# Multi-scale linear attention block followed by softmax non-local attention, four images

A Trainium2 kernel in raw Bass, and a series of changes to it. Each change is traced through the code, then its result is given.

The kernel processes four images one after another, and while image b is in its later phases the compute engines already work on the projections and depthwise convolution of image b + 1. Outside the setup and the softmax part, PE computes the matmuls and transposes into PSUM banks handed out as numbered slots: the A slots (`a_full`, `a_free`) go to ACT and the D slots (`d_full`, `d_free`) go mostly to DVE. The 5x5 depthwise convolution is split: DVE runs 100 taps per image that accumulate in `acc` (PSUM banks 6 and 7), while ACT makes 50 scaled products per image that Pool adds with 48 adds. Channel statistics come from DVE, the reciprocal square root from Pool in `rstd`, and the softmax part uses row maxima from DVE and `ACT.Exp` on ACT. Counting semaphores carry all ordering between engines, with thresholds computed from the image index and fixed per-image totals.

## The inputs

The reference program's inputs, by name, type and shape:

~~~text
x: float32 [4, 256, 32, 32]
L0_conv_wq: float32 [256, 256]
L0_conv_wk: float32 [256, 256]
L0_conv_wv: float32 [256, 256]
L0_conv_dw_kernel: float32 [768, 1, 5, 5]
L0_conv_pw_kernel: float32 [768, 8, 1, 1]
L0_conv_proj_kernel: float32 [256, 512, 1, 1]
L0_conv_bn_gamma: float32 [256]
L0_conv_bn_beta: float32 [256]
L0_conv_bn_mean: float32 [256]
L0_conv_bn_var: float32 [256]
L1_conv_f_w: float32 [256, 256]
L1_conv_f_b: float32 [256]
L1_conv_g_w: float32 [256, 256]
L1_conv_g_b: float32 [256]
L1_conv_h_w: float32 [256, 256]
L1_conv_h_b: float32 [256]
L1_conv_o_w: float32 [256, 256]
L1_conv_o_b: float32 [256]
~~~

## The kernel

This version passes the check below.

~~~python
from contextlib import ExitStack
import numpy as np
import concourse.bass as bass
from concourse import mybir
ALU = mybir.AluOpType
ACT = mybir.ActivationFunctionType
AX = mybir.AxisListType
F32 = mybir.dt.float32
F32R = mybir.dt.float32r
P = 128
B = 4
C = 256
SIDE = 32
N = SIDE * SIDE
CK = C // P
HALF = N // 2
NB = N // P
D = 8
HEADS = C // D
HPT = P // D
TILES = 3 * CK
TAPS = 5
PAD = TAPS // 2
ROW = SIDE + PAD
IMG = (SIDE + 2 * PAD) * ROW + PAD
IMG += -IMG % 4
KV0 = PAD * ROW
RB = -(-SIDE * ROW // P)
SCW = P + 1
SDW = P + HPT
ATT_EPS = 1e-15
BN_EPS = 1e-5
NORM_EPS = 1e-5
NTAPS = TAPS * TAPS
DVE_TILES = (2, 3, 0, 1)
POOL_TILES = (4, 5)
KV_TILES = (2, 4, 5, 3)
Q_TILES = (0, 1)
DVE_TAPS = len(DVE_TILES) * NTAPS
KV_TAPS = DVE_TAPS - len(Q_TILES) * NTAPS
PRODUCTS = len(POOL_TILES) * NTAPS
POOL_ADDS = PRODUCTS - len(POOL_TILES)
RSTD_AT = 21
CARRY = 18
TAPS_VALUES = 10
PRODUCTS_VALUES = 5
A_BANKS = 4
D_BANKS = 2
A_RAWKV, A_RAWQ, A_KVT, A_PWQ, A_PWKV, A_TR, A_HT = 2 * len(KV_TILES), 2 * len(Q_TILES), RB, 2 * CK, NB, 2 * CK, NB // 2
D_SC, D_OUT, D_PROJ, D_FG = 1, NB, 2 * CK, 4 * CK
A_FIRST = A_RAWKV + A_KVT + A_RAWQ + A_TR
A_BODY = A_FIRST + A_PWQ + A_PWKV + A_TR + A_HT
D_FIRST = D_SC + D_OUT
D_BODY = 2 * D_FIRST + D_PROJ + D_FG
def conv_seq_kernel(nc, x, wqkv, dw, pw, proj, bn, fgw, hw, ow, l1b, masks, out):
    with ExitStack() as ctx:
        def sb(name, shape, dt=F32):
            return ctx.enter_context(nc.sbuf_tensor(name, shape, dt))
        def sem(name):
            return ctx.enter_context(nc.semaphore(name))
        x_in = sb("x_in", [P, CK, N])
        hi = sb("hi", [P, CK, N], F32R)
        lo = sb("lo", [P, CK, N], F32R)
        raw = sb("raw", [P, TILES, IMG])
        conv = sb("conv", [P, TILES, N])
        qp = sb("qp", [P, CK, N])
        prod = sb("prod", [P, 2, N])
        kv = sb("kv", [P, RB * C + NB * C])
        vt = sb("vt", [P, RB, CK, SCW + 1])
        sd = sb("sd", [P, CK, SDW])
        oc = sb("oc", [P, 4, N])
        x1 = sb("x1", [P, CK, N])
        f_hi = sb("f_hi", [P, CK, N], F32R)
        f_lo = sb("f_lo", [P, CK, N], F32R)
        g_hi = sb("g_hi", [P, CK, N], F32R)
        g_lo = sb("g_lo", [P, CK, N], F32R)
        wqkv_hi = sb("wqkv_hi", [P, CK, TILES * P], F32R)
        wqkv_lo = sb("wqkv_lo", [P, CK, TILES * P], F32R)
        fg_hi = sb("fg_hi", [P, 2, CK, C], F32R)
        fg_lo = sb("fg_lo", [P, 2, CK, C], F32R)
        pw_sb = sb("pw_sb", [P, TILES, P])
        proj_sb = sb("proj_sb", [P, 2 * CK, C])
        dw_sb = sb("dw_sb", [P, TILES, NTAPS])
        oh_w = sb("oh_w", [P, CK, C])
        mask_sb = sb("mask_sb", [P, 2 * P + HPT])
        bn_sb = sb("bn_sb", [P, 4, CK])
        l1b_sb = sb("l1b_sb", [P, 4, CK])
        small = sb("small", [P, 12, 8])
        ident = mask_sb[:, 0:P]
        mask_blk = mask_sb[:, P:2 * P]
        mask_head = mask_sb[:, 2 * P:2 * P + HPT]
        kt = kv[:, 0:RB * C].rearrange("p (j c) -> p j c", c=C)
        ot = kv[:, RB * C:].rearrange("p (j c) -> p j c", c=C)
        pt = kv[:, 0:NB * HALF].rearrange("p (j q) -> p j q", q=HALF)
        ht = oc[:, 2:4, :].rearrange("p a (j c) -> p (a j) c", c=C)
        nf = qp[:, :, :]
        raw_img = raw[:, :, 0:(SIDE + 2 * PAD) * ROW].rearrange("p t (y x) -> p t y x", x=ROW)
        wqkv_st = conv[:, 0:2, :].rearrange("p a n -> p (a n)")[:, 0:CK * TILES * P].rearrange(
            "p (k m) -> p k m", k=CK)
        fg_st = conv[:, 2, :].rearrange("p (w k m) -> p w k m", w=2, k=CK)
        hw_st = conv[:, 3, 0:CK * C].rearrange("p (k m) -> p k m", k=CK)
        ow_st = conv[:, 3, CK * C:].rearrange("p (k m) -> p k m", k=CK)
        gamma, beta, mean, var = (bn_sb[:, i, :] for i in range(4))
        f_b, g_b, h_b, o_b = (l1b_sb[:, i, :] for i in range(4))
        bn_ve, bn_scale, bn_shift, minus_half, oh_b = (small[:, i, 0:CK] for i in range(5))
        neg_max, row_sum, row_rcp = (small[:, i, :] for i in (5, 6, 7))
        stat_ve, stat_rstd = (small[:, i, 0:CK] for i in (8, 9))
        bn_tmp = small[:, 10, 0:CK]
        stats = sb("stats", [P, CK, 2, 6])
        mv = sb("mv", [P, CK, 2])
        den = sb("den", [P, 2, CK * HPT])
        ps = ctx.enter_context(nc.psum_tensor("ps", [P, 8, 512], F32))
        acc = ps[:, 6:8, :].rearrange("p a n -> p (a n)").rearrange("p (y x) -> p y x", x=SIDE)
        w_loaded = sem("w_loaded")
        x_loaded = sem("x_loaded")
        res_loaded = sem("res_loaded")
        stored = sem("stored")
        prep_act = sem("prep_act")
        prep_dve = sem("prep_dve")
        prep_pe = sem("prep_pe")
        prep_pool = sem("prep_pool")
        hi_ready = sem("hi_ready")
        lo_ready = sem("lo_ready")
        a_full = sem("a_full")
        a_free = sem("a_free")
        d_full = sem("d_full")
        d_free = sem("d_free")
        conv_dve = sem("conv_dve")
        prod_ready = sem("prod_ready")
        conv_pool = sem("conv_pool")
        dve_step = sem("dve_step")
        res_biased = sem("res_biased")
        var_ready = sem("var_ready")
        rstd_ready = sem("rstd_ready")
        norm_ready = sem("norm_ready")
        norm_hi = sem("norm_hi")
        norm_lo = sem("norm_lo")
        fg_hi_ready = sem("fg_hi_ready")
        e_full = sem("e_full")
        max_ready = sem("max_ready")
        exp_done = sem("exp_done")
        rcp_ready = sem("rcp_ready")
        p_ready = sem("p_ready")
        t_full = sem("t_full")
        t_free = sem("t_free")
        pv_full = sem("pv_full")
        pv_free = sem("pv_free")
        STEPS_OUT = 2 * NB
        STEPS_BODY = 2 * STEPS_OUT + 2 * CK
        PREP_STEPS = 4
        def a_base(b):
            return A_FIRST + A_BODY * b
        def d_base(b):
            return D_FIRST + D_BODY * b
        def a_offsets(with_next):
            o, at = {}, 0
            for name, n in (("pwkv", A_PWKV), ("raw_kv", A_RAWKV * with_next), ("kvt", A_KVT * with_next),
                            ("pwq", A_PWQ), ("raw_q", A_RAWQ * with_next), ("tr_pw", A_TR), ("tr_raw", A_TR * with_next), ("ht", A_HT)):
                o[name] = at
                at += n
            return o
        def d_offsets(with_next):
            o, at = {}, 0
            for name, n in (("sc_pw", D_SC), ("out_pw", D_OUT), ("sc_raw", D_SC * with_next),
                            ("out_raw", D_OUT * with_next), ("proj", D_PROJ), ("fg", D_FG)):
                o[name] = at
                at += n
            return o
        FIRST_A = {"raw_kv": 0, "kvt": A_RAWKV, "raw_q": A_RAWKV + A_KVT, "tr_raw": A_RAWKV + A_KVT + A_RAWQ}
        FIRST_D = {"sc_raw": 0, "out_raw": D_SC}
        def a_bank(slot):
            return ps[:, slot % A_BANKS, :]
        def d_bank(slot):
            return ps[:, 4 + slot % D_BANKS, :]
        def tap_view(t, i):
            o = i // TAPS * ROW + i % TAPS
            return raw[:, t, o:o + SIDE * ROW].rearrange("p (y x) -> p y x", x=ROW)[:, :, 0:SIDE]
        block = ctx.enter_context(nc.Block())
        @block.sync
        def _(sp):
            def load_x(b):
                sp.dma_start(x_in[:], x[b]).then_inc(x_loaded, 16)
            def load_residual(b):
                sp.dma_start(x1[:], x[b]).then_inc(res_loaded, 16)
            def body(b, with_next, with_second):
                if with_second:
                    sp.wait_ge(lo_ready, 2 * (b + 2))
                    load_x(b + 2)
                for q in range(2):
                    cols = slice(q * HALF, (q + 1) * HALF)
                    sp.wait_ge(pv_free, 4 * b + 2 * (q + 1))
                    sp.dma_start(out[b][:, :, cols], x1[:, :, cols]).then_inc(stored, 16)
                sp.wait_ge(stored, 32 * (b + 1))
                if with_next:
                    load_residual(b + 1)
            sp.dma_start(wqkv_st, wqkv).then_inc(w_loaded, 16)
            load_x(0)
            sp.dma_start(mask_sb[:], masks).then_inc(w_loaded, 16)
            sp.dma_start(dw_sb[:], dw).then_inc(w_loaded, 16)
            sp.dma_start(bn_sb[:], bn).then_inc(w_loaded, 16)
            sp.dma_start(l1b_sb[:], l1b).then_inc(w_loaded, 16)
            sp.dma_start(fg_st, fgw).then_inc(w_loaded, 16)
            sp.dma_start(hw_st, hw).then_inc(w_loaded, 16)
            sp.dma_start(ow_st, ow).then_inc(w_loaded, 16)
            sp.dma_start(pw_sb[:], pw).then_inc(w_loaded, 16)
            sp.dma_start(proj_sb[:], proj).then_inc(w_loaded, 16)
            load_residual(0)
            sp.wait_ge(lo_ready, 2)
            load_x(1)
            with sp.Fori(0, B - 2) as b:
                body(b, True, True)
            body(B - 2, True, False)
            body(B - 1, False, False)
        @block.tensor
        def _(pe):
            def wait_slot(free, count, banks):
                if not isinstance(count, int) or count >= banks:
                    pe.wait_ge(free, count - banks + 1)
            def split_product(dst, terms):
                n = 3 * len(terms)
                k = 0
                for lh, ll, rh, rl in terms:
                    for l, r in ((lh, rh), (lh, rl), (ll, rh)):
                        mm = pe.matmul(dst, l, r, start=(k == 0), stop=(k == n - 1))
                        k += 1
                return mm
            def raw_qkv(b, base, slot, tiles):
                for u in range(2 * len(tiles)):
                    t, h = tiles[u // 2], u % 2
                    if u < 2:
                        pe.wait_ge(lo_ready, 2 * b + h + 1)
                    wait_slot(a_free, base + u, A_BANKS)
                    cols = slice(h * HALF, (h + 1) * HALF)
                    split_product(a_bank(slot + u), [
                        (wqkv_hi[:, k, t * P:(t + 1) * P], wqkv_lo[:, k, t * P:(t + 1) * P],
                         hi[:, k, cols], lo[:, k, cols]) for k in range(CK)]).then_inc(a_full, 1)
            def kv_transposes(b, base, slot, raw_done):
                pe.wait_ge(a_free, raw_done)
                for j in range(A_KVT):
                    wait_slot(a_free, base + j, A_BANKS)
                    n = min(P, IMG - KV0 - j * P)
                    for t in range(CK, TILES):
                        c0 = (t - CK) * P
                        mm = pe.transpose(a_bank(slot + j)[0:n, c0:c0 + P],
                                          raw[:, t, KV0 + j * P:KV0 + j * P + n], ident)
                    mm.then_inc(a_full, 1)
            def scores(base, slot, kv_done, blocks):
                pe.wait_ge(a_free, kv_done)
                wait_slot(d_free, base, D_BANKS)
                dst = d_bank(slot)
                for h in range(CK):
                    for j in range(blocks):
                        mm = pe.matmul(dst[:, h * C:h * C + SCW], kt[:, j, h * P:(h + 1) * P],
                                       vt[:, j, h, 0:SCW], start=(j == 0), stop=(j == blocks - 1))
                mm.then_inc(d_full, 1)
            def outputs(base, slot, q_done):
                pe.wait_ge(d_free, base)
                pe.wait_ge(a_free, q_done)
                for j in range(D_OUT):
                    wait_slot(d_free, base + j, D_BANKS)
                    dst = d_bank(slot + j)
                    for h in range(CK):
                        mm = pe.matmul(dst[:, h * SDW:(h + 1) * SDW], qp[:, h, j * P:(j + 1) * P],
                                       sd[:, h, :], start=True, stop=True)
                    mm.then_inc(d_full, 1)
            def out_transposes(base, slot, out_done):
                for u in range(A_TR):
                    t, h = u // 2, u % 2
                    pe.wait_ge(d_free, out_done)
                    wait_slot(a_free, base + u, A_BANKS)
                    for i in range(4):
                        mm = pe.transpose(a_bank(slot + u)[:, i * P:(i + 1) * P],
                                          ot[:, 4 * h + i, t * P:(t + 1) * P], ident)
                    mm.then_inc(a_full, 1)
            def energy(b, i):
                if i >= 2:
                    pe.wait_ge(exp_done, 8 * b + i - 1)
                q = slice(i * P, (i + 1) * P)
                pair = 2 * (i % 2)
                steps = [(f_hi[:, k, q], g) for k in range(CK) for g in (g_hi, g_lo)]
                steps += [(f_lo[:, k, q], g_hi) for k in range(CK)]
                for s, (lhs, g) in enumerate(steps):
                    k = (s // 2) if s < 2 * CK else s - 2 * CK
                    for h in range(2):
                        mm = pe.matmul(ps[:, pair + h, :], lhs, g[:, k, h * HALF:(h + 1) * HALF],
                                       start=(s == 0), stop=(s == len(steps) - 1))
                mm.then_inc(e_full, 1)
            def p_transposes(b, i):
                pe.wait_ge(p_ready, 8 * b + i + 1)
                for u in range(2):
                    if i > 0:
                        pe.wait_ge(t_free, 16 * b + 2 * (i - 1) + u + 1)
                    if i == NB // 2:
                        pe.wait_ge(pv_free, 4 * b + u + 1)
                    for j in range(4):
                        key = (4 * u + j) * P
                        mm = pe.transpose(ps[:, 4 + u, j * P:(j + 1) * P], qp[:, i % 2, key:key + P], ident)
                    mm.then_inc(t_full, 1)
            def values(b, q):
                pe.wait_ge(t_free, 16 * b + 8 * (q + 1))
                for c in range(CK):
                    for j in range(NB):
                        mm = pe.matmul(ps[:, 4 + c, :], ht[:, j, c * P:(c + 1) * P], pt[:, j, :],
                                       start=(j == 0), stop=(j == NB - 1))
                    mm.then_inc(pv_full, 1)
            def body(b, with_next):
                ao, do = a_offsets(with_next), d_offsets(with_next)
                a0, d0 = a_base(b), d_base(b)
                pe.wait_ge(conv_dve, DVE_TAPS * b + KV_TAPS)
                pe.wait_ge(conv_pool, POOL_ADDS * (b + 1))
                for j in range(A_PWKV):
                    u = ao["pwkv"] + j
                    wait_slot(a_free, a0 + u, A_BANKS)
                    for t in range(CK, TILES):
                        c0 = (t - CK) * P
                        mm = pe.matmul(a_bank(u)[:, c0:c0 + P], conv[:, t, j * P:(j + 1) * P], pw_sb[:, t, :],
                                       start=True, stop=True)
                    mm.then_inc(a_full, 1)
                if with_next:
                    raw_qkv(b + 1, a0 + ao["raw_kv"], ao["raw_kv"], KV_TILES)
                scores(d0, 0, a0 + ao["pwkv"] + A_PWKV, NB)
                if with_next:
                    kv_transposes(b + 1, a0 + ao["kvt"], ao["kvt"], a0 + ao["kvt"])
                pe.wait_ge(conv_dve, DVE_TAPS * (b + 1))
                for i in range(A_PWQ):
                    t, h = i // 2, i % 2
                    u = ao["pwq"] + i
                    wait_slot(a_free, a0 + u, A_BANKS)
                    pe.matmul(a_bank(u), pw_sb[:, t, :], conv[:, t, h * HALF:(h + 1) * HALF],
                              start=True, stop=True).then_inc(a_full, 1)
                outputs(d0 + do["out_pw"], do["out_pw"], a0 + ao["pwq"] + A_PWQ)
                if with_next:
                    raw_qkv(b + 1, a0 + ao["raw_q"], ao["raw_q"], Q_TILES)
                    scores(d0 + do["sc_raw"], do["sc_raw"], a0 + ao["kvt"] + A_KVT, RB)
                out_transposes(a0 + ao["tr_pw"], ao["tr_pw"], d0 + do["out_pw"] + D_OUT)
                if with_next:
                    outputs(d0 + do["out_raw"], do["out_raw"], a0 + ao["raw_q"] + A_RAWQ)
                pe.wait_ge(a_free, a0 + ao["tr_pw"] + A_TR)
                for u in range(D_PROJ):
                    c, h = u // 2, u % 2
                    s = do["proj"] + u
                    wait_slot(d_free, d0 + s, D_BANKS)
                    for k in range(2 * CK):
                        mm = pe.matmul(d_bank(s), proj_sb[:, k, c * P:(c + 1) * P],
                                       oc[:, k, h * HALF:(h + 1) * HALF], start=(k == 0), stop=(k == 2 * CK - 1))
                    mm.then_inc(d_full, 1)
                if with_next:
                    out_transposes(a0 + ao["tr_raw"], ao["tr_raw"], d0 + do["out_raw"] + D_OUT)
                pe.wait_ge(d_free, d0 + do["proj"] + D_PROJ)
                for u in range(A_HT):
                    s = ao["ht"] + u
                    wait_slot(a_free, a0 + s, A_BANKS)
                    for i in range(2):
                        n = slice((2 * u + i) * P, (2 * u + i + 1) * P)
                        for k in range(CK):
                            mm = pe.matmul(a_bank(s)[:, i * C:(i + 1) * C], x1[:, k, n], oh_w[:, k, :],
                                           start=(k == 0), stop=(k == CK - 1))
                    mm.then_inc(a_full, 1)
                pe.wait_ge(norm_lo, CK * (b + 1))
                for u in range(D_FG):
                    w, c, h = u // 4, (u // 2) % 2, u % 2
                    s = do["fg"] + u
                    wait_slot(d_free, d0 + s, D_BANKS)
                    cols, m = slice(h * HALF, (h + 1) * HALF), slice(c * P, (c + 1) * P)
                    split_product(d_bank(s), [(fg_hi[:, w, k, m], fg_lo[:, w, k, m], hi[:, k, cols], lo[:, k, cols])
                                              for k in range(CK)]).then_inc(d_full, 1)
                pe.wait_ge(a_free, a0 + ao["ht"] + A_HT)
                pe.wait_ge(d_free, d0 + do["fg"] + D_FG)
                for i in range(NB + 2):
                    if i < NB:
                        energy(b, i)
                    if i == NB // 2 + 2:
                        values(b, 0)
                    if i >= 2:
                        p_transposes(b, i - 2)
                values(b, 1)
                if with_next:
                    pe.wait_ge(exp_done, 8 * (b + 1))
                    pe.wait_ge(pv_free, 4 * (b + 1))
            pe.wait_ge(w_loaded, 16 * 10)
            for m in range(CK):
                for k in range(CK):
                    mm = pe.matmul(ps[:, 6, m * C:(m + 1) * C], hw_st[:, k, m * P:(m + 1) * P], ow_st[:, k, :],
                                   start=(k == 0), stop=(k == CK - 1))
            mm.then_inc(prep_pe, 1)
            for m in range(CK):
                for k in range(CK):
                    mm = pe.matmul(ps[:, 7, m:m + 1], ow_st[:, k, m * P:(m + 1) * P], h_b[:, k:k + 1],
                                   start=(k == 0), stop=(k == CK - 1))
            mm.then_inc(prep_pe, 1)
            pe.wait_ge(prep_dve, 2)
            raw_qkv(0, 0, 0, KV_TILES)
            kv_transposes(0, FIRST_A["kvt"], FIRST_A["kvt"], A_RAWKV)
            raw_qkv(0, FIRST_A["raw_q"], FIRST_A["raw_q"], Q_TILES)
            scores(FIRST_D["sc_raw"], 0, FIRST_A["kvt"] + A_KVT, RB)
            outputs(FIRST_D["out_raw"], FIRST_D["out_raw"], FIRST_A["raw_q"] + A_RAWQ)
            out_transposes(FIRST_A["tr_raw"], FIRST_A["tr_raw"], D_FIRST)
            pe.wait_ge(a_free, A_FIRST)
            with pe.Fori(0, B - 1) as b:
                body(b, True)
            body(B - 1, False)
        @block.scalar
        def _(act):
            def split_x(b):
                act.wait_ge(x_loaded, 16 * (b + 1))
                for h in range(2):
                    cols = slice(h * HALF, (h + 1) * HALF)
                    act.activation(hi[:, :, cols], x_in[:, :, cols], ACT.Copy).then_inc(hi_ready, 1)
            def raw_qkv(base, slot, tiles, products):
                for u in range(2 * len(tiles)):
                    t, h = tiles[u // 2], u % 2
                    act.wait_ge(a_full, base + u + 1)
                    src = a_bank(slot + u)
                    if t < CK:
                        act.activation(qp[:, t, h * HALF:(h + 1) * HALF], src, ACT.Relu)
                    y0 = PAD + h * SIDE // 2
                    act.copy(raw_img[:, t, y0:y0 + SIDE // 2, PAD:PAD + SIDE],
                             src.rearrange("p (y x) -> p y x", x=SIDE)).then_inc(a_free, 1)
                    products(u)
            def conv_products(b, images, used, first, last):
                for n in range(first, min(last, PRODUCTS)):
                    t, i = POOL_TILES[n % 2], n // 2
                    m = n - len(POOL_TILES)
                    if n == 0:
                        act.wait_ge(a_free, images)
                        if used is not None:
                            act.wait_ge(a_full, used)
                    if m >= 2:
                        act.wait_ge(conv_pool, POOL_ADDS * b + m - 1)
                    dst = conv[:, t, :] if i == 0 else prod[:, m % 2, :]
                    act.activation(dst.rearrange("p (y x) -> p y x", x=SIDE), tap_view(t, i), ACT.Copy,
                                   scale=dw_sb[:, t, i:i + 1]).then_inc(prod_ready, 1)
            def keys_values(base, slot, units, used, products):
                if used is not None:
                    act.wait_ge(d_full, used)
                for j in range(units):
                    act.wait_ge(a_full, base + j + 1)
                    src = a_bank(slot + j)
                    act.activation(kt[:, j, :], src[:, 0:C], ACT.Relu)
                    act.copy(vt[:, j, :, 0:P], src[:, C:2 * C].rearrange("p (h d) -> p h d", h=CK)).then_inc(a_free, 1)
                    products(j)
            def out_transposes(base, slot, o0, products):
                for u in range(A_TR):
                    t, h = u // 2, u % 2
                    act.wait_ge(a_full, base + u + 1)
                    act.copy(oc[:, o0 + t, h * HALF:(h + 1) * HALF], a_bank(slot + u)).then_inc(a_free, 1)
                    products(u)
            def none(u):
                pass
            def body(b, with_next):
                ao, do = a_offsets(with_next), d_offsets(with_next)
                a0, d0 = a_base(b), d_base(b)
                done = [0]
                def products(n):
                    if with_next:
                        conv_products(b + 1, a0 + ao["kvt"], a0 + ao["raw_kv"], done[0], done[0] + n)
                        done[0] += n
                def every(k):
                    return lambda u: products(1) if u % k == k - 1 else None
                if with_next:
                    split_x(b + 1)
                keys_values(a0 + ao["pwkv"], ao["pwkv"], A_PWKV, None, none)
                if with_next:
                    act.wait_ge(conv_dve, DVE_TAPS * b + KV_TAPS)
                    act.wait_ge(conv_pool, POOL_ADDS * (b + 1))
                    raw_qkv(a0 + ao["raw_kv"], ao["raw_kv"], KV_TILES, none)
                    products(2)
                    keys_values(a0 + ao["kvt"], ao["kvt"], A_KVT, d0 + do["sc_pw"] + D_SC, every(2))
                for i in range(A_PWQ):
                    t, h = i // 2, i % 2
                    u = ao["pwq"] + i
                    act.wait_ge(a_full, a0 + u + 1)
                    act.activation(qp[:, t, h * HALF:(h + 1) * HALF], a_bank(u), ACT.Relu).then_inc(a_free, 1)
                act.wait_ge(res_loaded, 16 * (b + 1))
                for k in range(CK):
                    mm = act.activation(x1[:, k, :], x1[:, k, :], ACT.Identity, bias=bn_shift[:, k:k + 1])
                mm.then_inc(res_biased, 1)
                if with_next:
                    products(2)
                    act.wait_ge(conv_dve, DVE_TAPS * (b + 1))
                    raw_qkv(a0 + ao["raw_q"], ao["raw_q"], Q_TILES, every(1))
                out_transposes(a0 + ao["tr_pw"], ao["tr_pw"], CK, every(2))
                products(8)
                if with_next:
                    act.wait_ge(d_full, d0 + do["proj"] + D_PROJ)
                    out_transposes(a0 + ao["tr_raw"], ao["tr_raw"], 0, every(1))
                for u in range(A_HT):
                    s = ao["ht"] + u
                    act.wait_ge(a_full, a0 + s + 1)
                    act.copy(ht[:, 2 * u:2 * u + 2, :],
                             a_bank(s).rearrange("p (i c) -> p i c", i=2)).then_inc(a_free, 1)
                    if u % 2:
                        products(1)
                for c in range(CK):
                    act.wait_ge(norm_ready, CK * b + c + 1)
                    act.activation(hi[:, c, :], nf[:, c, :], ACT.Copy).then_inc(norm_hi, 1)
                for u in range(D_FG):
                    w, c, h = u // 4, (u // 2) % 2, u % 2
                    act.wait_ge(d_full, d0 + do["fg"] + u + 1)
                    act.activation((f_hi, g_hi)[w][:, c, h * HALF:(h + 1) * HALF], d_bank(do["fg"] + u),
                                   ACT.Identity, bias=(f_b, g_b)[w][:, c:c + 1]).then_inc(fg_hi_ready, 1)
                    if u % 4 == 3:
                        products(1)
                def exps(i):
                    act.wait_ge(max_ready, 8 * b + i + 1)
                    if i >= 2:
                        act.wait_ge(t_full, 16 * b + 2 * (i - 2) + 2)
                    pair = 2 * (i % 2)
                    act.activation(qp[:, i % 2, :], ps[:, pair:pair + 2, :].rearrange("p a n -> p (a n)"), ACT.Exp,
                                   bias=neg_max[:, i:i + 1], accum_out=row_sum[:, i:i + 1]).then_inc(exp_done, 1)
                def normalise(i):
                    act.wait_ge(exp_done, 8 * b + i + 1)
                    act.wait_ge(rcp_ready, 8 * b + i + 1)
                    act.mul(qp[:, i % 2, :], qp[:, i % 2, :], row_rcp[:, i:i + 1]).then_inc(p_ready, 1)
                def transposed(i):
                    for u in range(2):
                        act.wait_ge(t_full, 16 * b + 2 * i + u + 1)
                        if i == NB // 2 and u == 0:
                            act.wait_ge(pv_full, 4 * b + 2)
                        q = (i % 4) * P
                        act.copy(pt[:, 4 * u:4 * u + 4, q:q + P],
                                 ps[:, 4 + u, :].rearrange("p (j q) -> p j q", j=4)).then_inc(t_free, 1)
                for i in range(NB + 2):
                    if i == NB // 2 + 2:
                        products(PRODUCTS_VALUES)
                    if i < NB:
                        exps(i)
                        products(i % 2)
                    if 1 <= i <= NB:
                        normalise(i - 1)
                    if i >= 2:
                        transposed(i - 2)
                    products(1)
                products(PRODUCTS)
            act.wait_ge(w_loaded, 160)
            act.activation(wqkv_hi[:], wqkv_st, ACT.Copy).then_inc(prep_act, 1)
            act.activation(fg_hi[:], fg_st, ACT.Copy).then_inc(prep_act, 1)
            split_x(0)
            act.wait_ge(prep_pe, 1)
            act.copy(oh_w[:], ps[:, 6, :].rearrange("p (k m) -> p k m", k=CK)).then_inc(prep_act, 1)
            act.wait_ge(prep_pool, 1)
            raw_qkv(0, 0, KV_TILES, none)
            act.wait_ge(prep_dve, 2)
            conv_products(0, A_RAWKV, None, 0, 2)
            done = [2]
            def products(u):
                conv_products(0, None, None, done[0], done[0] + 1)
                done[0] += 1
            keys_values(FIRST_A["kvt"], FIRST_A["kvt"], A_KVT, None, products)
            raw_qkv(FIRST_A["raw_q"], FIRST_A["raw_q"], Q_TILES, products)
            out_transposes(FIRST_A["tr_raw"], FIRST_A["tr_raw"], 0, products)
            conv_products(0, None, None, done[0], PRODUCTS)
            act.wait_ge(prep_dve, 3)
            with act.Fori(0, B - 1) as b:
                body(b, True)
            body(B - 1, False)
        @block.vector
        def _(dve):
            def tap(dst, t, i):
                w = dw_sb[:, t, i:i + 1]
                if i == 0:
                    return dve.tensor_scalar(dst, tap_view(t, i), w, None, ALU.mult)
                return dve.scalar_tensor_tensor(dst, tap_view(t, i), w, acc, ALU.mult, ALU.add)
            def conv_taps(b, kv0, q0, used, first, last):
                for n in range(first, min(last, DVE_TAPS)):
                    t, i = DVE_TILES[n // NTAPS], n % NTAPS
                    if i == 0:
                        made = q0 + 2 * (Q_TILES.index(t) + 1) if t in Q_TILES else kv0 + 2 * (KV_TILES.index(t) + 1)
                        dve.wait_ge(a_free, made)
                    if n > 0 or not isinstance(b, int):
                        dve.wait_ge(conv_dve, DVE_TAPS * b + n)
                    if i == NTAPS - 1 and used is not None:
                        dve.wait_ge(a_full, used[t in Q_TILES])
                    final = conv[:, t, :].rearrange("p (y x) -> p y x", x=SIDE)
                    tap(final if i == NTAPS - 1 else acc, t, i).then_inc(conv_dve, 1)
                return last
            def split_x(b):
                for h in range(2):
                    dve.wait_ge(hi_ready, 2 * b + h + 1)
                    cols = slice(h * HALF, (h + 1) * HALF)
                    dve.tensor_tensor(lo[:, :, cols], x_in[:, :, cols], hi[:, :, cols].bitcast(F32),
                                      ALU.subtract).then_inc(lo_ready, 1)
            def scores(base, slot):
                dve.wait_ge(d_full, base + 1)
                src = d_bank(slot)
                for h in range(CK):
                    num0, den0 = (HPT, 0) if h == 0 else (0, P)
                    dve.tensor_tensor(sd[:, h, num0:num0 + P], src[:, h * C:h * C + P], mask_blk, ALU.mult)
                    op = dve.tensor_scalar(sd[:, h, den0:den0 + HPT], mask_head, src[:, h * C + P:h * C + P + 1], None,
                                           ALU.mult)
                op.then_inc(d_free, 1)
            def outputs(base, slot, steps, ot_used, taps):
                for j in range(D_OUT):
                    dve.wait_ge(d_full, base + j + 1)
                    if j == 0 and ot_used is not None:
                        dve.wait_ge(a_full, ot_used)
                    src = d_bank(slot + j)
                    dn = den[:, j % 2, :]
                    dve.tensor_scalar(dn.rearrange("p (h g) -> p h g", h=CK),
                                      head_dens(src), ATT_EPS, None, ALU.add).then_inc(dve_step, 1)
                    taps(1)
                    dve.wait_ge(dve_step, steps + 2 * j + 1)
                    dve.reciprocal(dn, dn).then_inc(dve_step, 1)
                    taps(1)
                    dve.wait_ge(dve_step, steps + 2 * j + 2)
                    dve.tensor_tensor(ot[:, j, :].rearrange("p (g d) -> p g d", d=D),
                                      src[:, HPT:HPT + C].rearrange("p (g d) -> p g d", d=D),
                                      dn.unsqueeze(2).to_broadcast([P, CK * HPT, D]), ALU.mult).then_inc(d_free, 1)
            def body(b, with_next):
                ao, do = a_offsets(with_next), d_offsets(with_next)
                a0, d0 = a_base(b), d_base(b)
                s0 = PREP_STEPS + STEPS_OUT + STEPS_BODY * b
                done = [0]
                def taps(n):
                    if with_next:
                        last = min(done[0] + n, DVE_TAPS - CARRY)
                        conv_taps(b + 1, a0 + ao["raw_kv"], a0 + ao["raw_q"],
                                  (a0 + ao["raw_kv"], a0 + ao["pwq"] + A_PWQ), done[0], last)
                        done[0] = last
                if with_next:
                    split_x(b + 1)
                conv_taps(b, None, None, (a0, a0), DVE_TAPS - CARRY, DVE_TAPS)
                scores(d0, 0)
                taps(6)
                outputs(d0 + do["out_pw"], do["out_pw"], s0, None, lambda n: None)
                if with_next:
                    taps(8)
                    scores(d0 + do["sc_raw"], do["sc_raw"])
                    taps(2)
                    outputs(d0 + do["out_raw"], do["out_raw"], s0 + STEPS_OUT,
                            a0 + ao["tr_pw"] + A_TR, lambda n: None)
                    taps(3)
                st = s0 + (2 if with_next else 1) * STEPS_OUT
                dve.wait_ge(res_biased, b + 1)
                def statistics(c):
                    dve.wait_ge(d_free, d0 + do["proj"] + 2 * (c + 1))
                    for h in range(2):
                        op = dve.bn_stats(stats[:, c, h, :], x1[:, c, h * HALF:(h + 1) * HALF])
                    op.then_inc(dve_step, 1)
                    dve.wait_ge(dve_step, st + 2 * c + 1)
                    taps(1)
                    dve.bn_aggr(mv[:, c, :], stats[:, c, :, :]).then_inc(dve_step, 1)
                    dve.wait_ge(dve_step, st + 2 * c + 2)
                    dve.tensor_scalar(stat_ve[:, c:c + 1], mv[:, c, 1:2], NORM_EPS, None, ALU.add).then_inc(var_ready, 1)
                def normalise(c):
                    dve.wait_ge(rstd_ready, CK * b + c + 1)
                    dve.tensor_scalar(nf[:, c, :], x1[:, c, :], mv[:, c, 0:1], stat_rstd[:, c:c + 1],
                                      ALU.subtract, ALU.mult).then_inc(norm_ready, 1)
                for u in range(D_PROJ):
                    c, h = u // 2, u % 2
                    cols = slice(h * HALF, (h + 1) * HALF)
                    dve.wait_ge(d_full, d0 + do["proj"] + u + 1)
                    dve.scalar_tensor_tensor(x1[:, c, cols], d_bank(do["proj"] + u), bn_scale[:, c:c + 1],
                                             x1[:, c, cols], ALU.mult, ALU.add).then_inc(d_free, 1)
                    if u != 3:
                        taps(2)
                    if u == 2:
                        statistics(0)
                statistics(1)
                normalise(0)
                taps(1)
                normalise(1)
                for c in range(CK):
                    dve.wait_ge(norm_hi, CK * b + c + 1)
                    dve.wait_ge(norm_ready, CK * b + c + 1)
                    dve.tensor_tensor(lo[:, c, :], nf[:, c, :], hi[:, c, :].bitcast(F32),
                                      ALU.subtract).then_inc(norm_lo, 1)
                for u in range(D_FG):
                    w, c, h = u // 4, (u // 2) % 2, u % 2
                    cols = slice(h * HALF, (h + 1) * HALF)
                    dve.wait_ge(fg_hi_ready, 8 * b + u + 1)
                    dve.scalar_tensor_tensor((f_lo, g_lo)[w][:, c, cols], d_bank(do["fg"] + u),
                                             (f_b, g_b)[w][:, c:c + 1], (f_hi, g_hi)[w][:, c, cols].bitcast(F32),
                                             ALU.add, ALU.subtract).then_inc(d_free, 1)
                    taps(1)
                def final(q, taps_between):
                    cols = slice(q * HALF, (q + 1) * HALF)
                    for c in range(CK):
                        if c == 1:
                            taps(taps_between)
                        dve.wait_ge(pv_full, 4 * b + 2 * q + c + 1)
                        dve.scalar_tensor_tensor(x1[:, c, cols], ps[:, 4 + c, :], oh_b[:, c:c + 1], x1[:, c, cols],
                                                 ALU.add, ALU.add).then_inc(pv_free, 1)
                for i in range(NB + 1):
                    if i < NB:
                        dve.wait_ge(e_full, 8 * b + i + 1)
                        pair = 2 * (i % 2)
                        dve.tensor_reduce(neg_max[:, i:i + 1], ps[:, pair:pair + 2, :].rearrange("p a n -> p (a n)"),
                                          AX.X, ALU.max, negate=True).then_inc(max_ready, 1)
                    if i >= 1:
                        dve.wait_ge(exp_done, 8 * b + i)
                        dve.reciprocal(row_rcp[:, i - 1:i], row_sum[:, i - 1:i]).then_inc(rcp_ready, 1)
                        taps(2 + i % 2 if i != NB // 2 + 2 else TAPS_VALUES)
                    if i == NB // 2 + 2:
                        final(0, 0)
                taps(8)
                final(1, 5)
                taps(DVE_TAPS)
            def head_dens(src):
                groups = src[:, 0:CK * SDW].rearrange("p (c g) -> p c g", g=HPT)
                return groups[:, 0:CK * SDW // HPT:CK * SDW // HPT - 1, :]
            dve.memset(vt[:, :, :, P:SCW + 1], 1.0)
            dve.memset(sd[:], 0.0)
            dve.memset(minus_half, -0.5).then_inc(prep_dve, 1)
            dve.wait_ge(w_loaded, 160)
            dve.wait_ge(prep_act, 2)
            dve.tensor_tensor(wqkv_lo[:], wqkv_st, wqkv_hi[:].bitcast(F32), ALU.subtract)
            dve.tensor_tensor(fg_lo[:], fg_st, fg_hi[:].bitcast(F32), ALU.subtract).then_inc(prep_dve, 1)
            split_x(0)
            dve.tensor_scalar(bn_ve, var, BN_EPS, None, ALU.add).then_inc(dve_step, 1)
            dve.wait_ge(prep_pool, 2)
            dve.tensor_tensor(bn_scale, bn_tmp, gamma, ALU.mult).then_inc(dve_step, 1)
            dve.wait_ge(dve_step, 2)
            dve.tensor_tensor(bn_tmp, bn_scale, mean, ALU.mult).then_inc(dve_step, 1)
            dve.wait_ge(dve_step, 3)
            dve.tensor_tensor(bn_shift, beta, bn_tmp, ALU.subtract).then_inc(prep_dve, 1)
            dve.wait_ge(prep_pe, 2)
            dve.tensor_tensor(oh_b, ps[:, 7, 0:CK], o_b, ALU.add).then_inc(dve_step, 1)
            dve.wait_ge(dve_step, 4)
            dve.wait_ge(prep_act, 3)
            conv_taps(0, 0, FIRST_A["raw_q"], None, 0, 12)
            scores(FIRST_D["sc_raw"], 0)
            outputs(FIRST_D["out_raw"], FIRST_D["out_raw"], PREP_STEPS, None, lambda n: None)
            conv_taps(0, 0, FIRST_A["raw_q"], None, 12, DVE_TAPS - CARRY)
            with dve.Fori(0, B - 1) as b:
                body(b, True)
            body(B - 1, False)
        @block.gpsimd
        def _(pool):
            def rstd(b, c):
                pool.wait_ge(var_ready, CK * b + c + 1)
                pool.tensor_tensor(stat_rstd[:, c:c + 1], stat_ve[:, c:c + 1], minus_half[:, c:c + 1],
                                   ALU.pow).then_inc(rstd_ready, 1)
            def conv_adds(b, first, last):
                for m in range(first, last):
                    t = POOL_TILES[m % 2]
                    pool.wait_ge(prod_ready, PRODUCTS * b + m + len(POOL_TILES) + 1)
                    if m >= 2:
                        pool.wait_ge(conv_pool, POOL_ADDS * b + m - 1)
                    pool.tensor_tensor(conv[:, t, :], conv[:, t, :], prod[:, m % 2, :], ALU.add).then_inc(conv_pool, 1)
            pool.memset(raw[:], 0.0).then_inc(prep_pool, 1)
            pool.wait_ge(dve_step, 1)
            pool.tensor_tensor(bn_tmp, bn_ve, minus_half, ALU.pow).then_inc(prep_pool, 1)
            conv_adds(0, 0, POOL_ADDS)
            with pool.Fori(0, B - 1) as b:
                conv_adds(b + 1, 0, RSTD_AT)
                rstd(b, 0)
                conv_adds(b + 1, RSTD_AT, RSTD_AT + 1)
                rstd(b, 1)
                conv_adds(b + 1, RSTD_AT + 1, POOL_ADDS)
            rstd(B - 1, 0)
            rstd(B - 1, 1)
def _partitioned(a, rows):
    return np.ascontiguousarray(np.moveaxis(a.reshape(rows, P, *a.shape[1:]), 0, 1))
def kernel(x, L0_conv_wq, L0_conv_wk, L0_conv_wv, L0_conv_dw_kernel, L0_conv_pw_kernel, L0_conv_proj_kernel,
           L0_conv_bn_gamma, L0_conv_bn_beta, L0_conv_bn_mean, L0_conv_bn_var, L1_conv_f_w, L1_conv_f_b,
           L1_conv_g_w, L1_conv_g_b, L1_conv_h_w, L1_conv_h_b, L1_conv_o_w, L1_conv_o_b):
    import concourse.bacc as bacc
    from concourse.bass_utils import run_bass_kernel_spmd
    a = np.asarray
    kind, head, d = np.meshgrid(np.arange(3), np.arange(HEADS), np.arange(D), indexing="ij")
    order = (3 * D * head + D * kind + d).reshape(-1)
    wqkv = np.concatenate([a(L0_conv_wq), a(L0_conv_wk), a(L0_conv_wv)], 0)[order]
    dw = a(L0_conv_dw_kernel).reshape(3 * C, NTAPS)[order]
    pw = a(L0_conv_pw_kernel).reshape(3 * C, D)[order]
    pw_bd = np.zeros((P, TILES, P), pw.dtype)
    for oc_ in range(P):
        g = oc_ // D * D
        pw_bd[g:g + D, :, oc_] = pw.reshape(TILES, P, D)[:, oc_, :].T
    masks = np.concatenate([np.eye(P), np.kron(np.eye(HPT), np.ones((D, D))), np.kron(np.eye(HPT), np.ones((D, 1)))],
                           1).astype(np.float32)
    arrays = {
        "x_dram": np.ascontiguousarray(a(x).reshape(B, CK, P, N).transpose(0, 2, 1, 3)),
        "wqkv_dram": _partitioned(np.ascontiguousarray(wqkv.T), CK),
        "dw_dram": _partitioned(dw, TILES),
        "pw_dram": pw_bd,
        "proj_dram": _partitioned(np.ascontiguousarray(a(L0_conv_proj_kernel).reshape(C, 2 * C).T), 2 * CK),
        "bn_dram": np.ascontiguousarray(np.stack([a(v).reshape(CK, P).T for v in (
            L0_conv_bn_gamma, L0_conv_bn_beta, L0_conv_bn_mean, L0_conv_bn_var)], 1)),
        "fg_dram": np.ascontiguousarray(np.stack([_partitioned(np.ascontiguousarray(a(w).T), CK) for w in (
            L1_conv_f_w, L1_conv_g_w)], 1)),
        "hw_dram": _partitioned(a(L1_conv_h_w), CK),
        "ow_dram": _partitioned(np.ascontiguousarray(a(L1_conv_o_w).T), CK),
        "l1b_dram": np.ascontiguousarray(np.stack([a(v).reshape(CK, P).T for v in (
            L1_conv_f_b, L1_conv_g_b, L1_conv_h_b, L1_conv_o_b)], 1)),
        "masks_dram": masks,
    }
    nc = bacc.Bacc("TRN2", target_bir_lowering=False, num_devices=1)
    ins = [nc.dram_tensor(n, v.shape, mybir.dt.from_np(v.dtype), kind="ExternalInput").ap() for n, v in arrays.items()]
    out = nc.dram_tensor("out_dram", (B, P, CK, N), F32, kind="ExternalOutput").ap()
    x_ap, wqkv_ap, dw_ap, pw_ap, proj_ap, bn_ap, fg_ap, hw_ap, ow_ap, l1b_ap, masks_ap = ins
    conv_seq_kernel(nc, x_ap, wqkv_ap, dw_ap, pw_ap, proj_ap, bn_ap, fg_ap, hw_ap, ow_ap, l1b_ap, masks_ap, out)
    r = run_bass_kernel_spmd(nc, [arrays], core_ids=[0])
    got = r.results[0]["out_dram"]
    return np.ascontiguousarray(got.transpose(0, 2, 1, 3)).reshape(B, C, SIDE, SIDE)
~~~

## The check

Each version is built for the chip and then run in the instruction-level simulator with its race detector on. The run must end, and the outputs must be finite and agree with the reference within bounds. A version can fail by a data race (a PSUM bank conflict among them), a semaphore race, a deadlock, NaN or inf, wrong values, a read of memory that it has not written, or a refusal by the build. The simulator fills memory that was never written with NaN and refuses most reads of bytes that still belong to an earlier tile.

## Change 1, to the kernel above

~~~diff
--- before.py
+++ after.py
@@ -480,7 +480,7 @@
                     act.wait_ge(conv_dve, DVE_TAPS * (b + 1))
                     raw_qkv(a0 + ao["raw_q"], ao["raw_q"], Q_TILES, every(1))
                 out_transposes(a0 + ao["tr_pw"], ao["tr_pw"], CK, every(2))
-                products(8)
+                products(2)
                 if with_next:
                     act.wait_ge(d_full, d0 + do["proj"] + D_PROJ)
                     out_transposes(a0 + ao["tr_raw"], ao["tr_raw"], 0, every(1))
@@ -629,7 +629,6 @@
                     taps(2)
                     outputs(d0 + do["out_raw"], do["out_raw"], s0 + STEPS_OUT,
                             a0 + ao["tr_pw"] + A_TR, lambda n: None)
-                    taps(3)
                 st = s0 + (2 if with_next else 1) * STEPS_OUT
                 dve.wait_ge(res_biased, b + 1)
                 def statistics(c):
@@ -653,7 +652,7 @@
                     dve.scalar_tensor_tensor(x1[:, c, cols], d_bank(do["proj"] + u), bn_scale[:, c:c + 1],
                                              x1[:, c, cols], ALU.mult, ALU.add).then_inc(d_free, 1)
                     if u != 3:
-                        taps(2)
+                        taps(1)
                     if u == 2:
                         statistics(0)
                 statistics(1)
@@ -672,12 +671,9 @@
                     dve.scalar_tensor_tensor((f_lo, g_lo)[w][:, c, cols], d_bank(do["fg"] + u),
                                              (f_b, g_b)[w][:, c:c + 1], (f_hi, g_hi)[w][:, c, cols].bitcast(F32),
                                              ALU.add, ALU.subtract).then_inc(d_free, 1)
-                    taps(1)
-                def final(q, taps_between):
+                def final(q):
                     cols = slice(q * HALF, (q + 1) * HALF)
                     for c in range(CK):
-                        if c == 1:
-                            taps(taps_between)
                         dve.wait_ge(pv_full, 4 * b + 2 * q + c + 1)
                         dve.scalar_tensor_tensor(x1[:, c, cols], ps[:, 4 + c, :], oh_b[:, c:c + 1], x1[:, c, cols],
                                                  ALU.add, ALU.add).then_inc(pv_free, 1)
@@ -690,11 +686,11 @@
                     if i >= 1:
                         dve.wait_ge(exp_done, 8 * b + i)
                         dve.reciprocal(row_rcp[:, i - 1:i], row_sum[:, i - 1:i]).then_inc(rcp_ready, 1)
-                        taps(2 + i % 2 if i != NB // 2 + 2 else TAPS_VALUES)
+                        taps(2 if i != NB // 2 + 2 else TAPS_VALUES)
                     if i == NB // 2 + 2:
-                        final(0, 0)
+                        final(0)
                 taps(8)
-                final(1, 5)
+                final(1)
                 taps(DVE_TAPS)
             def head_dens(src):
                 groups = src[:, 0:CK * SDW].rearrange("p (c g) -> p c g", g=HPT)
~~~

The change cuts `products(8)` to `products(2)` on the scalar engine and removes or shrinks several `taps` calls on the vector engine, leaving `RSTD_AT` and `CARRY` as they were. Two things are to be checked: whether the products issued before the `norm_ready` wait cover the adds Pool makes before each `rstd`, and whether `taps` still reaches `DVE_TAPS - CARRY` by the end of `body`.

In the scalar `body` the products of the next image, ahead of `act.wait_ge(norm_ready, CK * b + c + 1)`, are `products(2)` (2), the `kvt` pass with `every(2)` over 9 units (4), `products(2)` (2), `raw_q` with `every(1)` (4), `tr_pw` with `every(2)` (2), the shortened `products(2)` (2), `tr_raw` (4) and the `A_HT` loop (2). That sums to 22. Pool runs `conv_adds(b + 1, 0, RSTD_AT)` before `rstd(b, 0)`. Add `m` needs `m` + 3 products of its image, so the last one, `m` = 20, needs 23 and stops one short.

The circle closes on the first trip. ACT waits for `norm_ready`, which DVE raises in `normalise(0)` behind its wait for `rstd_ready`. Pool raises `rstd_ready` in `rstd(b, 0)`, behind add 20. Add 20 needs the 23rd product, which stands after ACT's wait.

As for the taps, each call is capped at `DVE_TAPS - CARRY` = 82 and `taps(DVE_TAPS)` ends `body`, so the count itself closes. DVE is held in `normalise(0)` and never gets there.

Verdict: it deadlocks.

Result: the version deadlocked.

~~~text
DeadlockException: Deadlock detected!
simulate(): machine quiescent with 7 timeline(s) still parked — deadlock:
  Core 0: DVE waits for PL, PL waits for ACT, ACT waits for DVE.
  The program has branches, so an instruction said to be still to come may never run.
  Core 0: DVE is stuck at I-3285 (TensorScalarPtr, kernel.py:646): rstd_ready (Sem120) is 0 and must be >= 1. PL I-4125 (TensorTensor, kernel.py:728) would add 1, but comes 3 instructions after I-4117, where PL is stuck; 3 more instructions would add to it.
  Core 0: PL is stuck at I-4117 (RegisterAlu, just before kernel.py:736): prod_ready (Sem115) is 72 and must be >= 73. ACT I-1939 (Activation, kernel.py:431) adds 1 on each pass of its loop, and ACT is stuck in that loop at I-2165; 49 more instructions would add to it.
[cut]
~~~

## Change 2, to the kernel above

~~~diff
--- before.py
+++ after.py
@@ -40,8 +40,8 @@
 KV_TAPS = DVE_TAPS - len(Q_TILES) * NTAPS
 PRODUCTS = len(POOL_TILES) * NTAPS
 POOL_ADDS = PRODUCTS - len(POOL_TILES)
-RSTD_AT = 21
-CARRY = 18
+RSTD_AT = 19
+CARRY = 20
 TAPS_VALUES = 10
 PRODUCTS_VALUES = 5
 A_BANKS = 4
@@ -480,7 +480,7 @@
                     act.wait_ge(conv_dve, DVE_TAPS * (b + 1))
                     raw_qkv(a0 + ao["raw_q"], ao["raw_q"], Q_TILES, every(1))
                 out_transposes(a0 + ao["tr_pw"], ao["tr_pw"], CK, every(2))
-                products(8)
+                products(2)
                 if with_next:
                     act.wait_ge(d_full, d0 + do["proj"] + D_PROJ)
                     out_transposes(a0 + ao["tr_raw"], ao["tr_raw"], 0, every(1))
@@ -621,7 +621,7 @@
                     split_x(b + 1)
                 conv_taps(b, None, None, (a0, a0), DVE_TAPS - CARRY, DVE_TAPS)
                 scores(d0, 0)
-                taps(6)
+                taps(3)
                 outputs(d0 + do["out_pw"], do["out_pw"], s0, None, lambda n: None)
                 if with_next:
                     taps(8)
@@ -629,7 +629,6 @@
                     taps(2)
                     outputs(d0 + do["out_raw"], do["out_raw"], s0 + STEPS_OUT,
                             a0 + ao["tr_pw"] + A_TR, lambda n: None)
-                    taps(3)
                 st = s0 + (2 if with_next else 1) * STEPS_OUT
                 dve.wait_ge(res_biased, b + 1)
                 def statistics(c):
@@ -653,7 +652,7 @@
                     dve.scalar_tensor_tensor(x1[:, c, cols], d_bank(do["proj"] + u), bn_scale[:, c:c + 1],
                                              x1[:, c, cols], ALU.mult, ALU.add).then_inc(d_free, 1)
                     if u != 3:
-                        taps(2)
+                        taps(1)
                     if u == 2:
                         statistics(0)
                 statistics(1)
@@ -672,12 +671,9 @@
                     dve.scalar_tensor_tensor((f_lo, g_lo)[w][:, c, cols], d_bank(do["fg"] + u),
                                              (f_b, g_b)[w][:, c:c + 1], (f_hi, g_hi)[w][:, c, cols].bitcast(F32),
                                              ALU.add, ALU.subtract).then_inc(d_free, 1)
-                    taps(1)
-                def final(q, taps_between):
+                def final(q):
                     cols = slice(q * HALF, (q + 1) * HALF)
                     for c in range(CK):
-                        if c == 1:
-                            taps(taps_between)
                         dve.wait_ge(pv_full, 4 * b + 2 * q + c + 1)
                         dve.scalar_tensor_tensor(x1[:, c, cols], ps[:, 4 + c, :], oh_b[:, c:c + 1], x1[:, c, cols],
                                                  ALU.add, ALU.add).then_inc(pv_free, 1)
@@ -690,11 +686,11 @@
                     if i >= 1:
                         dve.wait_ge(exp_done, 8 * b + i)
                         dve.reciprocal(row_rcp[:, i - 1:i], row_sum[:, i - 1:i]).then_inc(rcp_ready, 1)
-                        taps(2 + i % 2 if i != NB // 2 + 2 else TAPS_VALUES)
+                        taps(2 if i != NB // 2 + 2 else TAPS_VALUES)
                     if i == NB // 2 + 2:
-                        final(0, 0)
+                        final(0)
                 taps(8)
-                final(1, 5)
+                final(1)
                 taps(DVE_TAPS)
             def head_dens(src):
                 groups = src[:, 0:CK * SDW].rearrange("p (c g) -> p c g", g=HPT)
~~~

The change sets `RSTD_AT` to 19 and `CARRY` to 20, cuts `products(8)` to `products(2)`, and issues fewer taps at several vector-engine points. Two things are to be checked: whether taps 80 to 99, carried in `acc`, finish before `conv` is read and `raw` overwritten, and whether the products issued before each `norm_ready` wait cover the adds Pool makes before each `rstd`.

Tile 1 owns taps 75 to 99. The prologue ends at `DVE_TAPS - CARRY` = 80, and `taps(DVE_TAPS)` brings every image to 80 however few taps came earlier. The next `body` runs 80 to 99 before `scores(d0, 0)`, each waiting for `conv_dve` at 100b + n, so tap 80 finds tap 79's sum in `acc`. PE reads `conv` tiles 0 and 1 for `pwq` past `pe.wait_ge(conv_dve, DVE_TAPS * (b + 1))`. ACT waits for the same count before `raw_q` overwrites `raw`, and tap 0 of the next image waits for it before it rewrites `acc`. All three stand behind tap 99.

ACT issues 2 + 4 + 2 + 4 + 2 + 2 + 4 + 2 = 22 products before its `norm_ready` waits. Pool's add `m` needs `m` + 3 of them. With `RSTD_AT` = 19, add 18 precedes `rstd(b, 0)` and needs 21; add 19 precedes `rstd(b, 1)` and needs 22. In the other direction, the 22nd product waits for 18 adds, all of which come before the first `rstd`. Neither engine waits on the other in a ring.

Verdict: it passes the check.

Result: the version passed the check.

## Change 3, to the kernel above

~~~diff
--- before.py
+++ after.py
@@ -561,16 +561,16 @@
                 if i == 0:
                     return dve.tensor_scalar(dst, tap_view(t, i), w, None, ALU.mult)
                 return dve.scalar_tensor_tensor(dst, tap_view(t, i), w, acc, ALU.mult, ALU.add)
-            def conv_taps(b, kv0, q0, used, first, last):
+            def conv_taps(b, kv0, q0, c0, first, last):
                 for n in range(first, min(last, DVE_TAPS)):
                     t, i = DVE_TILES[n // NTAPS], n % NTAPS
                     if i == 0:
                         made = q0 + 2 * (Q_TILES.index(t) + 1) if t in Q_TILES else kv0 + 2 * (KV_TILES.index(t) + 1)
                         dve.wait_ge(a_free, made)
-                    if n > 0 or not isinstance(b, int):
+                    if n > 0:
                         dve.wait_ge(conv_dve, DVE_TAPS * b + n)
-                    if i == NTAPS - 1 and used is not None:
-                        dve.wait_ge(a_full, used[t in Q_TILES])
+                    if i == NTAPS - 1 and c0 is not None:
+                        dve.wait_ge(a_full, c0)
                     final = conv[:, t, :].rearrange("p (y x) -> p y x", x=SIDE)
                     tap(final if i == NTAPS - 1 else acc, t, i).then_inc(conv_dve, 1)
                 return last
@@ -613,13 +613,11 @@
                 done = [0]
                 def taps(n):
                     if with_next:
-                        last = min(done[0] + n, DVE_TAPS - CARRY)
-                        conv_taps(b + 1, a0 + ao["raw_kv"], a0 + ao["raw_q"],
-                                  (a0 + ao["raw_kv"], a0 + ao["pwq"] + A_PWQ), done[0], last)
-                        done[0] = last
+                        conv_taps(b + 1, a0 + ao["raw_kv"], a0 + ao["raw_q"], a0 + ao["raw_kv"], done[0], done[0] + n)
+                        done[0] += n
                 if with_next:
                     split_x(b + 1)
-                conv_taps(b, None, None, (a0, a0), DVE_TAPS - CARRY, DVE_TAPS)
+                taps(6)
                 scores(d0, 0)
                 taps(6)
                 outputs(d0 + do["out_pw"], do["out_pw"], s0, None, lambda n: None)
~~~

The change drops the carried taps from the vector `body`, puts `taps(6)` there, removes the cap in `taps`, and gives `conv_taps` one `a_full` threshold for all tiles. Two things are to be checked: whether `conv_dve` reaches `DVE_TAPS` for the first image after the prologue's `DVE_TAPS - CARRY`, and whether waiting for `raw_kv` keeps `conv` query tiles intact until the `pwq` matmuls read them.

The prologue still ends with `conv_taps(0, 0, FIRST_A["raw_q"], None, 12, DVE_TAPS - CARRY)`, so `conv_dve` stands at 82 when the loop begins. The vector `body` now starts image 1 with `taps(6)`. Tap 0 waits only for `a_free`, since `if n > 0:` skips its `conv_dve` wait; it overwrites `acc` and raises the count to 83. Tap 1 waits for `DVE_TAPS * b + n` with image index 1, which is 101.

Only DVE raises `conv_dve`, and taps 82 to 99 of image 0 are no longer issued, so DVE waits for its own later instructions. PE finishes the `kvt` slots and stops at `pe.wait_ge(conv_dve, DVE_TAPS * (b + 1))`, 100 against 83. ACT then waits for the first `pwq` slot, `a_full` 51 against 50.

The single threshold does not decide this. Query taps 74 and 99 stand after `outputs` for `out_pw` in DVE's stream; its `d_full` comes from PE behind `pe.wait_ge(a_free, q_done)`, so the `pwq` matmuls have read `conv` by then. The stop at tap 1 comes earlier.

Verdict: it deadlocks.

Result: the version deadlocked.

~~~text
DeadlockException: Deadlock detected!
simulate(): machine quiescent with 7 timeline(s) still parked — deadlock:
  Core 0: DVE waits for an instruction of its own.
  The program has branches, so an instruction said to be still to come may never run.
  Core 0: DVE is stuck at I-2873 (TensorScalarPtr, kernel.py:563): conv_dve (Sem114) is 83 and must be >= 101. DVE I-2867 (TensorScalarPtr, kernel.py:562) adds 1 on each pass of its loop, and DVE is stuck in that loop at I-2873; 99 more instructions would add to it.
  Core 0: PL is stuck at I-3961 (RegisterAlu, just before kernel.py:738): prod_ready (Sem115) is 56 and must be >= 57. ACT I-1939 (Activation, kernel.py:431) adds 1 on each pass of its loop, and ACT is stuck in that loop at I-2004; 49 more instructions would add to it.
[cut]
~~~
